# A change to a kernel

A Trainium2 kernel in raw Bass. Each change is traced through the code before it is run; then its result is given, and at the end why.

## The inputs

The reference program's inputs, by name, type and shape:

~~~text
x: float32 [2, 1024, 256]
ctx_1024: float32 [2, 64, 256]
g_xattn: float32 [1]
g_ffn: float32 [1]
L0_xattn_Wq: float32 [256, 16, 64]
L0_xattn_bq: float32 [16, 64]
L0_xattn_Wk: float32 [256, 16, 64]
L0_xattn_bk: float32 [16, 64]
L0_xattn_Wv: float32 [256, 16, 64]
L0_xattn_bv: float32 [16, 64]
L0_xattn_Wo: float32 [16, 64, 256]
L0_xattn_bo: float32 [256]
L0_ffn_W_gate_router: float32 [256, 8]
L0_ffn_expert_bias: float32 [8]
L0_ffn_Wg: float32 [8, 256, 192]
L0_ffn_Wu: float32 [8, 256, 192]
L0_ffn_Wd: float32 [8, 192, 256]
L0_ffn_Wg_s: float32 [256, 192]
L0_ffn_Wu_s: float32 [256, 192]
L0_ffn_Wd_s: float32 [192, 256]
~~~

## The kernel

This version passes the check below. Parts that the changes do not touch are left out, as marked.

~~~python
from contextlib import ExitStack
import concourse.bass as bass
from concourse import mybir
F32 = mybir.dt.float32
F32R = mybir.dt.float32r
I32 = mybir.dt.int32
U32 = mybir.dt.uint32
ALU = mybir.AluOpType
ACT = mybir.ActivationFunctionType
AX_X = mybir.AxisListType.X
P = 128
B, SEQ, D = 2, 1024, 256
KV = 64
H, DH = 16, 64
HP = H // 2
HK = H * KV
KC = D // P
E, F = 8, 192
FH = F // 2
TOKENS = B * SEQ
T = TOKENS // P
TB = SEQ // P
TOPK = 2
SLOT_TILES = (TOKENS * TOPK + E * (P - 1)) // P
Q = SLOT_TILES + 1
RING = 4
TURNS = 2
# ... lines 28 to 35 stand in the diff
ROUTE_EPS = 1e-20
FAR = 8192.0
BIG = 3.0e38
def flamingo_layer(nc, x, ctx_kv, g_xattn, g_ffn, Wq, bq, Wk, bk, Wv, bv, Wo, bo,
                   W_router, expert_bias, Wg, Wu, Wd, Wg_s, Wu_s, Wd_s, out):
    stack = ExitStack()
    with stack:
        def sb(name, shape, dt=F32):
            return stack.enter_context(nc.sbuf_tensor(name, shape, dt))
        def sem(name):
            return stack.enter_context(nc.semaphore(name))
# ... lines 47 to 54 left out
        B_hi, B_lo = [AB[:, :, 1, :].rearrange("p b (c d) -> p b c d", d=D) for AB in (AB_hi, AB_lo)]
        q_sum = sb("q_sum", [P, HP])
# ... lines 57 to 64 stand in the diff
        gates = sb("gates", [P, 2])
        tgate = sb("tgate", [P, 2])
        half_tgf = sb("half_tgf", [P, 1])
# ... lines 68 to 83 left out
        pT_lo = sb("pT_lo", [P, HP, P], F32R)
# ... lines 85 to 90 left out
        silu_first = sb("silu_first", [P, 1])
        rstd2 = sb("rstd2", [P, 1])
        shift2 = sb("shift2", [P, 1])
        xn2 = sb("xn2", [P, KEEP, ROW])
        xn2T_hi = [sb(f"xn2T_hi{q}", [P, KC, P], F32R) for q in range(2)]
        xn2T_lo = [sb(f"xn2T_lo{q}", [P, KC, P], F32R) for q in range(2)]
        tanh_g = sb("tanh_g", [P, F])
# ... lines 98 to 105 stand in the diff
        upper_f = late_hid[:, 0, 0:P]
        upper = sb("upper", [P, P], F32R)
        ones_r = sb("ones_r", [P, P], F32R)
        before = sb("before", [P, E, E])
# ... lines 110 to 117 left out
        mask = sb("mask", [P, T, E], F32R)
        carry = sb("carry", [P, E], F32R)
# ... lines 120 to 130 left out
        tile_off = sb("tile_off", [1, Q])
# ... lines 132 to 138 stand in the diff
        xg = [probs[:, RING * D + k * ROW:RING * D + (k + 1) * ROW] for k in range(RING - 1)]
        xg.append(pT_hi[:, :, :].rearrange("p c s -> p (c s)")[:, 0:ROW].bitcast(F32))
# ... lines 141 to 154 left out
        raw_ds = fb("raw_ds", [FH, 2, D])
# ... lines 156 to 163 left out
        bank = [stack.enter_context(nc.psum_tensor(f"bank{i}", [P, 512], F32)) for i in range(2, 8)]
        scores_ps = stack.enter_context(nc.psum_tensor("scores_ps", [P, HK], F32))
# ... lines 166 to 168 left out
        rank_at, count_ps = route[:, 0:4 * E], route[:, 32:32 + E]
# ... lines 170 to 172 left out
        lhT_ps = pT_ps
        late_ps = [scores_ps[:, 0:512], scores_ps[:, 512:1024], att_ps]
# ... lines 175 to 178 left out
        rows_dram = nc.dram_tensor("rows_dram", [(PAD_TILE + 1) * P, ROW], F32, kind="Internal").ap()
# ... lines 180 to 190 left out
        const_route = sem("const_route")
        route_step = sem("route_step")
# ... lines 193 to 195 left out
        rank_ps_done = sem("rank_ps_done")
# ... lines 197 to 202 stand in the diff
        pads_put = sem("pads_put")
# ... lines 204 to 208 left out
        gathered = [sem(f"gathered{k}") for k in range(RING)]
        scattered = [sem(f"scattered{k}") for k in range(RING)]
# ... lines 211 to 217 left out
        ehT_hi_done = sem("ehT_hi_done")
# ... lines 219 to 225 stand in the diff
        plane1_added = sem("plane1_added")
        late_read = sem("late_read")
# ... lines 228 to 244 left out
        wsh_hi_done = sem("wsh_hi_done")
        wsh_done = sem("wsh_done")
# ... lines 247 to 274 left out
        tanh_done = sem("tanh_done")
# ... lines 276 to 283 stand in the diff
        w_hi_done = sem("w_hi_done")
# ... lines 285 to 287 left out
        GC = HP // NG
        FOLD_JOBS = HP // 2
        B_BANKS = [bank[i] for i in (0, 1, 2, 4, 5)]
# ... lines 291 to 294 left out
        def expert_loop(eng, step):
            turns = (SLOT_TILES - 5 - 2 * RING) // (TURNS * RING)
# ... lines 297 to 315 left out
        def after(eng, s, n):
            if not isinstance(n, int) or n > 0:
                eng.wait_ge(s, n)
        def store(eng, c):
            b, t = c // (TB // 2), 2 * c % TB
            eng.dma_start(out[b, t * P:(t + 2) * P, :].rearrange("(t p) d -> p t d", p=P),
                          x_sb[:, 2 * c:2 * c + 2, :]).then_inc(out_stored, 16)
# ... lines 323 to 335 stand in the diff
            sp.dma_start(ctx_sb[:, :], ctx_kv.rearrange("b s d -> (b s) d")).then_inc(ld_ctx, 16)
# ... lines 337 to 352 left out
            sp.dma_start(raw_sh[:, :, 2 * F:], W_router.rearrange("(k p) e -> p k e", p=P)).then_inc(ld_sh, 16)
# ... lines 354 to 360 stand in the diff
                for half, W in enumerate((Wg, Wu)):
# ... lines 362 to 364 left out
            sp.dma_start(rows_dram[PAD_TILE * P:(PAD_TILE + 1) * P, :], pad_rows[:, :]).then_inc(pads_put, 16)
            for n in range(4):
                if n < 2:
                    sp.wait_ge(w_lo_done, E - 1 + n)
                else:
# ... lines 370 to 376 stand in the diff
            for r in range(KEEP):
                sp.wait_ge(rows_put[r], 16 * TOPK * T // KEEP)
            sp.wait_ge(pads_put, 16 * (E + 1))
            def expert_step(j, k, i):
                n = j + RING
                if k % RING == 0 and in_tiles(n):
                    sp.load(src_regs, tile_src[0:1, bass.ds(n, RING)])
                    sources[:] = [sp.snap(r, min_val=0, max_val=PAD_TILE * P) for r in src_regs]
                if in_tiles(n):
# ... lines 386 to 394 stand in the diff
                sp.wait_ge(scattered[r], 16 * len(range(r, SLOT_TILES, RING)))
            sp.wait_ge(late_added, NB)
# ... lines 397 to 400 left out
        def _(pool):
# ... lines 402 to 407 left out
            nc.gpsimd.affine_select(out=ident[:, :], in_=ident[:, :], compare_op=ALU.not_equal, fill=1.0,
                                    base=0, pattern=[[-1, P]], channel_multiplier=1).then_inc(const_step, 1)
# ... lines 410 to 414 left out
            nc.gpsimd.iota(iota_e[:, :], [[1, E]], base=0, channel_multiplier=0,
                           allow_small_or_imprecise_dtypes=True).then_inc(const_route, 1)
            nc.gpsimd.iota(base_tiles[:, :], [[REGION, E]], base=0, channel_multiplier=0,
                           allow_small_or_imprecise_dtypes=True).then_inc(const_route, 1)
            nc.gpsimd.iota(iota_q[:, :], [[1, Q]], base=0, channel_multiplier=0,
                           allow_small_or_imprecise_dtypes=True).then_inc(const_route, 1)
            nc.gpsimd.memset(xn2[:, :, D:ROW], 0.0).then_inc(pad_ready, 1)
            nc.gpsimd.memset(pad_rows[:, :], 0.0).then_inc(pad_ready, 1)
            pool.wait_ge(pad_ready, 2)
            nc.gpsimd.iota(pair_row[:, :], [[TOPK * P, T]], base=0, channel_multiplier=TOPK,
                           allow_small_or_imprecise_dtypes=True).then_inc(const_route, 1)
# ... lines 426 to 435 stand in the diff
                ts = slice(b * TB, (b + 1) * TB)
                pool.wait_ge(mv1_done, (b + 1) * TB)
                nc.gpsimd.tensor_scalar(ve1[:, ts], mv1[:, ts, 1], LN_EPS, None, ALU.add).then_inc(ln1_step, 1)
# ... lines 439 to 441 left out
                nc.gpsimd.tensor_tensor(shift1[:, ts], mv1[:, ts, 0], rstd1[:, ts], ALU.mult).then_inc(ln1_step, 1)
                pool.wait_ge(ln1_step, 4 * b + 3)
                nc.gpsimd.tensor_scalar(shift1[:, ts], shift1[:, ts], -1.0, 1.0, ALU.mult, ALU.add).then_inc(ln1_step, 1)
# ... lines 445 to 454 left out
            def put_batch(b, part=slice(None)):
                pool.wait_ge(slot_done, b + 1)
                pool.wait_ge(payload_done, b + 1)
                for t in list(range(*BATCHES[b]))[part]:
                    put_rows(t)
# ... lines 460 to 468 left out
            def step(t, q):
# ... lines 470 to 482 left out
                if 2 + E <= t < 6 + E:
                    n = t - 2 - E
                    part = slice(4 * n, 4 * n + 4)
# ... lines 486 to 498 left out
                if t == 12:
                    put_batch(2, slice(0, 2))
                if t == 13:
                    put_batch(2, slice(2, 3))
                if t == 14:
                    put_batch(3, slice(0, 1))
                if t == 15:
# ... lines 506 to 513 stand in the diff
            def expert_step(j, k, i):
                s = j - 2
                ks = (k - 2) % RING
                if in_tiles(s):
                    pool.wait_ge(ycopy_done, s + 1)
                    pool.sem_inc(pool_held, 1)
                    nc.gpsimd.indirect_dma_start(routed_dram[:, :], bass.IndirectOffsetOnAxis(ap=sct_idx[(k - 2) % (2 * RING)][:, 0:1], axis=0),
                                                 y_sb[ks][:, :], None, bounds_check=TOPK * TOKENS - 1,
                                                 oob_is_err=False).then_inc(scattered[ks], 16)
                if isinstance(j, int) and 0 <= j < NB // 2:
# ... lines 524 to 532 stand in the diff
            nc.scalar.activation(tgate[:, :], gates[:, :], ACT.Tanh).then_inc(gates_done, 1)
            act.wait_ge(gates_done, 1)
            nc.scalar.activation(half_tgf[:, :], tgate[:, 1:2], ACT.Copy, scale=0.5).then_inc(gates_done, 1)
            for j in range(HP // 2):
                act.wait_ge(q_beta_done, j + 1)
                for c in (2 * j, 2 * j + 1):
                    nc.scalar.activation(WqT[:, c, :], bank[j][:, (c % 2) * D:(c % 2 + 1) * D], ACT.Identity,
                                         scale=DH ** -0.5, bias=q_beta[:, c:c + 1]).then_inc(wqT_done, 1)
            for kc in range(KC):
                for j in range(FOLD_JOBS):
                    n = kc * FOLD_JOBS + j
                    act.wait_ge(A_ps, n + 1)
                    nc.scalar.activation(fold_cols(A_hi[:, :, kc, :], j), fold_ps(n), ACT.Copy).then_inc(A_hi_done, 1)
            act.wait_ge(ln1_step, 4)
            def B_high(pairs):
                for c in pairs:
                    act.wait_ge(B_ps, c + 1)
                    nc.scalar.activation(B_hi[:, :, c, :], B_BANKS[c % 5][:, :].rearrange("p (b d) -> p b d", b=B),
                                         ACT.Copy, scale=tgate[:, 0:1]).then_inc(B_hi_done, 1)
            def between(t):
# ... lines 553 to 561 stand in the diff
            def gates_of_shared(v):
                act.wait_ge(h_done, v + 1)
                nc.scalar.activation(exp_neg[:, v, :], h_ps[:, 2 * F:2 * F + E], ACT.Exp,
                                     scale=-1.0).then_inc(logit_done, 1)
                after(act, gact_done, v)
                nc.scalar.activation(tanh_g[:, :], h_ps[:, 0:F], ACT.Tanh, scale=0.5).then_inc(tanh_done, 1)
            def second_norm(w):
                act.wait_ge(ln2_step, 4 * w + 4)
                after(act, rows_put[w % KEEP], 16 * TOPK * (w // KEEP))
                nc.scalar.activation(xn2[:, w % KEEP, D + TOPK:D + TOPK + 1], pair_row[:, w:w + 1], ACT.Copy)
                nc.scalar.activation(xn2[:, w % KEEP, 0:D], x_sb[:, w, :], ACT.Identity,
                                     scale=rstd2[:, 0:1], bias=shift2[:, 0:1]).then_inc(xn2_done, 1)
            def high_xn2(w, q):
                act.wait_ge(x2T_done, w + 1)
# ... lines 576 to 586 stand in the diff
                scores_first = t < 2
# ... lines 588 to 592 left out
                if inside(u):
                    act.wait_ge(xT_done, u + 1)
                    after(act, scores_done, u - 1)
                    nc.scalar.activation(xnT_hi[q][:, :, :], xT_ps[:, 0:D].rearrange("p (k s) -> p k s", k=KC),
                                         ACT.Copy).then_inc(xT_hi_done, 1)
# ... lines 598 to 611 left out
                if inside(n):
                    after(act, xT_done, n - 1)
                    nc.scalar.activation(xn[1 - q][:, :], x_sb[:, n, :], ACT.Identity,
                                         scale=rstd1[:, n:n + 1], bias=shift1[:, n:n + 1]).then_inc(xn_done, 1)
# ... lines 616 to 620 left out
                if 2 <= t < 2 + E:
                    e = t - 2
                    act.wait_ge(raw_loaded[q], 32 * (e // 2 + 1))
                    nc.scalar.activation(W_hi[:, KC * e:KC * (e + 1), :], raw_w[q], ACT.Copy).then_inc(w_hi_done, 1)
                if 2 + E <= t < 6 + E:
# ... lines 626 to 629 left out
                    nc.scalar.activation(Wd_hi[:, 4 * n:4 * n + 4, :], raw_d[n % 2][:, :, :], ACT.Copy).then_inc(wd_hi_done, 1)
            token_loop(step, between)
            def late_copy(z):
                act.wait_ge(late_done, z + 1)
# ... lines 634 to 654 stand in the diff
                if in_tiles(n):
                    act.wait_ge(gT_done, n + 1)
                    after(act, eh_done, n - 1)
                    nc.scalar.activation(xnT_hi[(k + 1) % 2][:, :, :], gT_ps[(k + 1) % 2][:, 0:D].rearrange("p (k s) -> p k s", k=KC),
                                         ACT.Copy).then_inc(gT_hi_done, 1)
                if in_tiles(j):
                    act.wait_ge(eh_done, j + 1)
                    after(act, ehid_done, j)
                    nc.scalar.activation(gate_act[:, :], eh_ps[k % 2][:, 0:F], ACT.Silu).then_inc(esilu_done, 1)
                if in_tiles(d):
                    act.wait_ge(ehT_done, d + 1)
# ... lines 666 to 675 stand in the diff
        @block.vector
        def _(dve):
            dve.wait_ge(ctxT_ps, 1)
            nc.vector.tensor_copy(ctxT[:, :, :], bank[0][:, 0:KC * P].rearrange("p (k s) -> p k s", k=KC)).then_inc(ctxT_done, 1)
            nc.vector.tensor_scalar(bias_cols[:, 0:HP], bank[0][:, 256:256 + HP], DH ** -0.5 / D, None, ALU.mult).then_inc(ctxT_done, 1)
            nc.vector.tensor_copy(bias_cols[:, HP:3 * HP], bank[0][:, 256 + HP:256 + 3 * HP]).then_inc(ctxT_done, 1)
            dve.wait_ge(ctxT_done, 3)
            for j in range(HP // 2):
                dve.wait_ge(wqT_ps, j + 1)
                nc.vector.tensor_reduce(q_sum[:, 2 * j:2 * j + 2], bank[j][:, :].rearrange("p (c d) -> p c d", c=2),
                                        AX_X, ALU.add).then_inc(q_sum_done, 1)
# ... lines 687 to 713 left out
            def finish_v():
                dve.wait_ge(zeroed, 3)
                for g in range(NG):
                    dve.wait_ge(kv_ps, NG + g + 1)
                    pairs = slice(g * GC, (g + 1) * GC)
                    for p in range(2):
                        rows = slice(64 * p, 64 * p + 64)
                        nc.vector.tensor_tensor(vT[rows, pairs, :, 64 * p:64 * p + 64],
                                                bank[4 + g][rows, :].rearrange("q (c b k) -> q c b k", b=B, k=KV),
                                                bias_cols[rows, 2 * HP + g * GC:2 * HP + (g + 1) * GC].unsqueeze(2).unsqueeze(3)
                                                .to_broadcast([64, GC, B, KV]), ALU.add).then_inc(kv_done, 1)
            def B_low(pairs):
                for c in pairs:
                    dve.wait_ge(B_hi_done, c + 1)
                    nc.vector.scalar_tensor_tensor(out=B_lo[:, :, c, :],
                                                   in0=B_BANKS[c % 5][:, :].rearrange("p (b d) -> p b d", b=B),
                                                   scalar=tgate[:, 0:1], in1=B_hi[:, :, c, :].bitcast(F32),
                                                   op0=ALU.mult, op1=ALU.subtract).then_inc(B_done, 1)
            def shared_low():
# ... lines 733 to 741 stand in the diff
            def chain(ins):
                steps[0] += 1
                ins.then_inc(route_step, 1)
                dve.wait_ge(route_step, steps[0])
            def choose(b):
                a, z = BATCHES[b]
                g = z - a
                part = score_at[:, 0:g * E].rearrange("p (t e) -> p t e", e=E)
                first = e_at[:, 0:g * TOPK].rearrange("p (t k) -> p t k", k=TOPK)
                dve.wait_ge(logit_done, z)
                chain(nc.vector.tensor_scalar(part, exp_neg[:, a:z, :], 1.0, None, ALU.add))
                chain(nc.vector.reciprocal(part, part))
                chain(nc.vector.tensor_tensor(choice[:, 0:g, :], part,
                                              expert_b[:, :].unsqueeze(1).to_broadcast([P, g, E]), ALU.add))
                for t in range(g):
                    largest = nc.vector.max(top[:, t, :], choice[:, t, :])
                chain(largest)
                for t in range(g):
                    index = nc.vector.max_index(top_e[:, t, :], top[:, t, :], choice[:, t, :])
                chain(index)
                nc.vector.tensor_tensor(first[:, :, 0], top_e[:, 0:g, 0], top_e[:, 0:g, 1], ALU.min)
                chain(nc.vector.tensor_tensor(first[:, :, 1], top_e[:, 0:g, 0], top_e[:, 0:g, 1], ALU.max))
                chain(nc.vector.tensor_tensor(hot[:, a:z, :, :], iota_e[:, :].unsqueeze(1).unsqueeze(1).to_broadcast([P, g, TOPK, E]),
                                              first.unsqueeze(3).to_broadcast([P, g, TOPK, E]), ALU.is_equal))
                r = a % KEEP
                n = min(g, KEEP - r)
                after(dve, rows_put[(z - 1) % KEEP], 16 * TOPK * ((z - 1) // KEEP))
                put = nc.vector.tensor_copy(xn2[:, r:r + n, D:D + TOPK], first[:, 0:n, :])
                if n < g:
                    put = nc.vector.tensor_copy(xn2[:, 0:g - n, D:D + TOPK], first[:, n:g, :])
                put.then_inc(payload_done, 1)
                with nc.allow_low_precision(reason="sums of zeros and ones"):
# ... lines 774 to 780 stand in the diff
                g = z - a
                rank = rank_at[:, 0:g * E].rearrange("p (t e) -> p t e", e=E)
                dve.wait_ge(rank_ps_done, b + 1)
                chain(nc.vector.tensor_tensor(hot_val[:, a:z, :, :], hot[:, a:z, :, :],
                                              rank.unsqueeze(2).to_broadcast([P, g, TOPK, E]), ALU.mult))
                with nc.allow_low_precision(reason="row numbers, whole and under 2 ** 15"):
                    nc.vector.tensor_reduce(slot_i[:, a:z, :], hot_val[:, a:z, :, :], AX_X, ALU.add).then_inc(slot_done, 1)
                if last:
                    return
                dve.wait_ge(mask_done, b + 1)
                chain(nc.vector.tensor_reduce(part_ps, mask[:, a:z, :].bitcast(F32).rearrange("p t e -> p e t"), AX_X, ALU.add))
# ... lines 792 to 797 stand in the diff
                chain(nc.vector.tensor_tensor(tiles_ps, ctiles_ps, base_tiles[:, :], ALU.subtract))
                chain(nc.vector.tensor_tensor(start_prod[:, :, :], before[:, :, :],
# ... lines 800 to 806 stand in the diff
                chain(nc.vector.tensor_tensor(tile_gap[:, :, :], cmp_ps[0:1, :, :],
                                              gap[0:1, :].unsqueeze(1).to_broadcast([1, Q, E]), ALU.mult))
                chain(nc.vector.tensor_reduce(tile_off[:, :], tile_gap[:, :, :], AX_X, ALU.add))
                chain(nc.vector.tensor_tensor(tile_off[:, :], tile_off[:, :], iota_q[0:1, :], ALU.add))
                nc.vector.tensor_scalar(tile_src[:, :], tile_off[:, :], float(PAD_TILE), float(P), ALU.min,
                                        ALU.mult).then_inc(tile_src_done, 1)
                chain(nc.vector.tensor_reduce(tile_e[:, :], cmp_ps, AX_X, ALU.add))
# ... lines 814 to 819 stand in the diff
                                               op0=ALU.add, op1=ALU.mult).then_inc(gact_done, 1)
                dve.wait_ge(gact_done, v + 1)
                nc.vector.tensor_tensor(late_hid[:, v, :], gate_act[:, :], h_ps[:, F:2 * F], ALU.mult).then_inc(hid_done, 1)
            def low_xn2(w, q):
# ... lines 824 to 835 stand in the diff
                dve.wait_ge(xn_done, t + 1)
                nc.vector.tensor_tensor(x_sb[:, t, :], att_ps[:, 0:D], x_sb[:, t, :], ALU.add).then_inc(x2_done, 1)
                dve.wait_ge(x2_done, t + 1)
                after(dve, mv2_done, t)
# ... lines 840 to 843 left out
            def step(t, q):
# ... lines 845 to 856 left out
                if inside(t):
                    for h in range(2):
                        dve.wait_ge(pT_hi_done, 2 * t + h + 1)
                        nc.vector.tensor_tensor(pT_lo[:, 4 * h:4 * h + 4, :], pT_ps[h][:, :].rearrange("p (c s) -> p c s", c=4),
                                                pT_hi[:, 4 * h:4 * h + 4, :].bitcast(F32), ALU.subtract).then_inc(pT_lo_done, 1)
                if inside(m):
                    dve.wait_ge(exp_done, m + 1)
                    after(dve, inv_done, m)
                    nc.vector.tensor_reduce(row_sum[:, :], prob[1 - q][:, :].rearrange("p (h k) -> p h k", k=KV),
                                            AX_X, ALU.add).then_inc(sum_done, 1)
                    dve.wait_ge(sum_done, m + 1)
                    after(dve, norm_done, m)
                    nc.vector.reciprocal(row_inv[:, :], row_sum[:, :]).then_inc(inv_done, 1)
                if t == -1:
                    B_low(range(HP // 2, HP))
# ... lines 872 to 877 stand in the diff
                    dve.wait_ge(scores_done, u + 1)
                    after(dve, sub_done, u)
# ... lines 880 to 882 left out
                if inside(u):
                    dve.wait_ge(max_done, u + 1)
                    after(dve, pT_done, 2 * t + 2)
                    nc.vector.tensor_tensor(prob[q][:, :].rearrange("p (h k) -> p h k", k=KV), sc,
                                            row_max[:, :].unsqueeze(2).to_broadcast([P, H, KV]),
                                            ALU.subtract).then_inc(sub_done, 1)
                for b, (_, z) in enumerate(BATCHES):
                    if z + 1 == t:
# ... lines 891 to 916 stand in the diff
            def pick():
                chain(nc.vector.tensor_tensor(hot_val[:, :, :, :], hot[:, :, :, :],
                                              score[:, :, :].unsqueeze(2).to_broadcast([P, T, TOPK, E]), ALU.mult))
                chain(nc.vector.tensor_reduce(picked[:, :, :], hot_val[:, :, :, :], AX_X, ALU.add))
# ... lines 921 to 927 left out
            def expert_step(j, k, i):
# ... lines 929 to 945 left out
                if in_tiles(n):
                    after(dve, scattered[kn], 16 * ring_turn(j, k, i, 1 - RING))
                    nc.vector.scalar_tensor_tensor(out=sct_idx[ki][:, :], in0=xg[kn][:, D:D + 1], scalar=tile_e[:, bass.ds(n, 1)],
                                                   in1=xg[kn][:, D + TOPK:D + TOPK + 1], op0=ALU.not_equal,
                                                   op1=ALU.add).then_inc(sct_idx_done, 1)
                if in_tiles(c):
                    dve.wait_ge(ey_done, c + 1)
                    after(dve, scattered[kc], 16 * ring_turn(j, k, i, -2))
                    nc.vector.tensor_copy(y_sb[kc][:, :], ey_ps[k % 2][:, 0:D]).then_inc(ycopy_done, 1)
                if in_tiles(d):
                    dve.wait_ge(ehT_hi_done, d + 1)
                    nc.vector.tensor_tensor(hT_lo[:, :, :], ehT_ps[kx][0:FH, 0:2 * P].rearrange("p (k s) -> p k s", k=2),
                                            hT_hi[:, :, :].bitcast(F32), ALU.subtract).then_inc(ehT_lo_done, 1)
            expert_loop(dve, expert_step)
# ... lines 960 to 981 stand in the diff
        def _(pe):
# ... lines 983 to 988 left out
            def project(W_sb, loaded):
                for g in range(NG):
                    pe.wait_ge(*loaded[g])
                    for c in range(g * GC, (g + 1) * GC):
                        for k in range(KC):
                            mm = nc.tensor.matmul(bank[4 + g][:, (c % GC) * P:(c % GC + 1) * P],
# ... lines 995 to 997 left out
            for j in range(HP // 2):
                if j % NG == 0:
                    pe.wait_ge(ld_q[j // NG], 16)
                for c in (2 * j, 2 * j + 1):
                    for k in range(KC):
                        mm = nc.tensor.transpose(bank[j][:, (c % 2) * D + k * P:(c % 2) * D + (k + 1) * P],
# ... lines 1004 to 1006 left out
            for kc in range(KC):
                for j in range(FOLD_JOBS):
# ... lines 1009 to 1012 left out
                    for c in (2 * j, 2 * j + 1):
                        mm = nc.tensor.matmul(fold_bank(n)[:, (c % 2) * 256:(c % 2) * 256 + 256],
# ... lines 1015 to 1021 left out
            def fold_v():
                pe.wait_ge(kv_done, 4 * NG)
                for c in range(HP):
                    after(pe, B_done, c - 4)
                    for b in range(B):
# ... lines 1027 to 1029 left out
                        mm = nc.tensor.matmul(B_BANKS[c % 5][:, b * D:(b + 1) * D], vT[:, c, b, :], Wo_sb[:, c, :],
                                              start=(c > 0), stop=True)
                    mm.then_inc(B_ps, 1)
            def between(t):
# ... lines 1034 to 1040 stand in the diff
                nc.tensor.matmul(out_ap, a_hi, b_hi, start=first, stop=False)
                nc.tensor.matmul(out_ap, a_hi, b_lo, start=False, stop=False)
                return nc.tensor.matmul(out_ap, a_lo, b_hi, start=False, stop=last)
            def shared_up(v, q):
                pe.wait_ge(x2T_lo_done, v + 1)
                after(pe, hid_done, v)
                after(pe, logit_done, v)
                for k in range(KC):
                    mm = split_product(h_ps[:, 0:2 * F + E], xn2T_hi[q][:, k, :], xn2T_lo[q][:, k, :],
                                       Wsh_hi[:, k, :], Wsh_lo[:, k, :], k == 0, k == KC - 1)
# ... lines 1051 to 1067 stand in the diff
                pe.wait_ge(mask_done, b + 1)
                pe.wait_ge(carry_done, b + 1)
                nc.tensor.matmul(rank_at[:, 0:g * E], upper[:, :], mask[:, a:z, :].rearrange("p t e -> p (t e)"),
                                 start=True, stop=False, skip_group_check=True)
                for n in range(1, g):
                    nc.tensor.matmul(rank_at[:, n * E:g * E], ones_r[:, :], mask[:, a:z - n, :].rearrange("p t e -> p (t e)"),
                                     start=False, stop=False, skip_group_check=True)
                nc.tensor.matmul(rank_at[:, 0:g * E], ones_r[:, :], carry[:, :].unsqueeze(1).to_broadcast([P, g, E]),
                                 start=False, stop=True, skip_group_check=True).then_inc(rank_ps_done, 1)
            def transpose_xn2(w):
                pe.wait_ge(xn2_done, w + 1)
                pe.wait_ge(xT_lo_done, min(w + 4, T))
                for k in range(KC):
                    mm = nc.tensor.transpose(xT_ps[:, k * P:(k + 1) * P], xn2[:, w % KEEP, k * P:(k + 1) * P], ident[:, :])
                mm.then_inc(x2T_done, 1)
            def attention(t):
                after(pe, x2_done, t)
                b = t // TB
                for c in range(HP):
                    if c % 4 == 0:
                        pe.wait_ge(pT_lo_done, 2 * t + c // 4 + 1)
                    mm = split_product(att_ps[:, 0:D], pT_hi[:, c, :], pT_lo[:, c, :],
# ... lines 1090 to 1092 left out
            def step(t, q):
                u, v, w = t + 2, t - 2, t - 1
                if inside(u):
# ... lines 1096 to 1098 left out
                    for k in range(KC):
                        mm = nc.tensor.transpose(xT_ps[:, k * P:(k + 1) * P], xn[q][:, k * P:(k + 1) * P], ident[:, :])
# ... lines 1101 to 1103 left out
                if inside(t):
                    pe.wait_ge(norm_done, t + 1)
                    for h in range(2):
                        after(pe, pT_lo_done, 2 * t - 1 + h)
                        for c in range(4):
                            mm = nc.tensor.transpose(pT_ps[h][:, c * P:(c + 1) * P],
                                                     prob[q][:, (4 * h + c) * P:(4 * h + c + 1) * P], ident[:, :])
                        mm.then_inc(pT_done, 1)
# ... lines 1112 to 1117 stand in the diff
                    pe.wait_ge(xT_lo_done, u + 1)
                    after(pe, sub_done, u)
                    b = u // TB
                    for half in range(2):
                        cols = slice(half * 512, half * 512 + 512)
                        acc = scores_ps[:, cols]
                        for k in range(KC):
                            mm = split_product(acc, xnT_hi[q][:, k, :], xnT_lo[q][:, k, :],
                                               A_hi[:, b, k, cols], A_lo[:, b, k, cols], k == 0, k == KC - 1)
                    mm.then_inc(scores_done, 1)
# ... lines 1128 to 1132 left out
            rank(4)
            shared_up(T - 2, T % 2)
            pe.wait_ge(pT_lo_done, 2 * T)
            late_transpose(0)
# ... lines 1137 to 1153 stand in the diff
            late_down(NB - 1)
# ... lines 1155 to 1157 left out
            pe.wait_ge(late_read, NB)
            row_regs = [pe.alloc_register(f"row{r}") for r in range(2 * RING)]
            rows = []
            def expert_step(j, k, i):
# ... lines 1162 to 1170 left out
                if in_tiles(n):
                    after(pe, gathered[kn], 16 * (ring_turn(j, k, i, 1) + 1))
                    after(pe, gT_lo_done, n - 1)
                    for c in range(KC):
                        mm = nc.tensor.transpose(gT_ps[(k + 1) % 2][:, c * P:(c + 1) * P], xg[kn][:, c * P:(c + 1) * P], ident[:, :])
# ... lines 1176 to 1223 left out
~~~

## The check

Each version is built for the chip and then run in the instruction-level simulator with its race detector on. The run must end, and the outputs must be finite and agree with the reference within bounds. A version can fail by a data race, a semaphore race, a deadlock, NaN or inf, wrong values, a read of memory that it has not written, or a refusal by the build. The simulator fills memory that was never written with NaN and refuses most reads of bytes that still belong to an earlier tile. The race detector takes semaphore waits and drains, with what follows from them, as order. Queue order serves between TensorE's matmuls and transposes, except in the row-tile case below; on another engine it does not order a compute instruction's write after an earlier compute instruction's read, whatever the distance. It also counts as data races, when nothing orders them, two engines on one PSUM bank and 32-partition quadrant, reads included; two matmuls from different row tiles of one tiling mode into one bank and quadrant; and two Pool instructions in which different Q7 cores both read or both write the same 16 partitions, the cores being counted from each operand's start partition. A wait on an engine's compute instruction covers its earlier compute instructions. Most reads of SBUF or PSUM bytes last written under another tensor's name are refused, padding included.

## Change 1, to the kernel above

~~~diff
--- before.py
+++ after.py
@@ -28,8 +28,10 @@
 ROW = D + 4
 REGION = T + 1
 PAD_TILE = E * REGION
-BATCHES = [(0, 4), (4, 7), (7, 10), (10, 12), (12, 14), (14, 16)]
-NB = 12
+BATCHES = [(0, 4), (4, 7), (7, 10), (10, 12), (12, 14), (14, 15), (15, 16)]
+COUNTED = 3
+PAD_ROWS = T - BATCHES[COUNTED][1] + 1
+NB = 11
 PLANE = 4
 KEEP = 8
 LN_EPS = 1e-5
@@ -57,8 +59,8 @@
         q_beta = sb("q_beta", [P, HP])
         Wsh_hi = sb("Wsh_hi", [P, KC, 2 * F + E], F32R)
         Wsh_lo = sb("Wsh_lo", [P, KC, 2 * F + E], F32R)
-        Wds_hi = sb("Wds_hi", [FH, 2, D], F32R)
-        Wds_lo = sb("Wds_lo", [FH, 2, D], F32R)
+        Wds = sb("Wds", [FH, 2, D])
+        lhT = [sb(f"lhT{q}", [FH, 2, P]) for q in range(2)]
         ident = sb("ident", [P, P])
         bo_row = sb("bo_row", [1, D])
         half_row = sb("half_row", [1, P])
@@ -98,8 +100,7 @@
         gate_act = sb("gate_act", [P, F])
         hid = sb("hid", [P, F])
         late_hid = sb("late_hid", [P, T, F])
-        lhT_hi, lhT_lo = [[pT_lo[0:FH, 4 * q + 2 * n:4 * q + 2 * n + 2, :] for q in range(2)] for n in range(2)]
-        hT_hi, hT_lo = lhT_hi[0], lhT_lo[0]
+        hT_hi, hT_lo = [pT_lo[0:FH, 2 * n:2 * n + 2, :] for n in range(2)]
         iota_e = sb("iota_e", [P, E])
         iota_q = sb("iota_q", [P, Q])
         base_tiles = sb("base_tiles", [P, E])
@@ -132,7 +133,8 @@
         tile_src = sb("tile_src", [1, Q], I32)
         tile_row = sb("tile_row", [1, RING + Q + RING], I32)
         pad_row = sb("pad_row", [1, E], I32)
-        low_tiles = sb("low_tiles", [1, 1], I32)
+        low_turns = sb("low_turns", [1, RING], I32)
+        ring_ahead = sb("ring_ahead", [1, RING])
         pad_rows = sb("pad_rows", [P, ROW])
         sct_idx = [sb(f"sct_idx{k}", [P, 1], I32) for k in range(2 * RING)]
         y_sb = [probs[:, k * D:(k + 1) * D] for k in range(RING)]
@@ -197,6 +199,7 @@
         slot_done = sem("slot_done")
         carry_done = sem("carry_done")
         count_ps_done = sem("count_ps_done")
+        pads_ps_done = sem("pads_ps_done")
         pad_row_done = sem("pad_row_done")
         pad_ready = sem("pad_ready")
         rows_put = [sem(f"rows_put{r}") for r in range(KEEP)]
@@ -219,7 +222,7 @@
         ehT_lo_done = sem("ehT_lo_done")
         ey_done = sem("ey_done")
         ycopy_done = sem("ycopy_done")
-        low_tiles_done = sem("low_tiles_done")
+        low_turns_done = sem("low_turns_done")
         plane0_loaded = [sem(f"plane0_loaded{c}") for c in range(T // PLANE)]
         plane1_loaded = [sem(f"plane1_loaded{c}") for c in range(CHUNKS)]
         plane0_added = sem("plane0_added")
@@ -276,8 +279,7 @@
         gact_done = sem("gact_done")
         hid_done = sem("hid_done")
         lhT_ps_done = sem("lhT_ps_done")
-        lhT_hi_done = sem("lhT_hi_done")
-        lhT_lo_done = sem("lhT_lo_done")
+        lhT_done = sem("lhT_done")
         late_done = sem("late_done")
         late_added = sem("late_added")
         raw_loaded = [sem("raw_loaded0"), sem("raw_loaded1")]
@@ -323,13 +325,14 @@
         def load_plane(eng, k, t, n, loaded):
             rows = routed_dram[t * TOPK * P:(t + n) * TOPK * P, :].rearrange("(t p k) d -> p t k d", p=P, k=TOPK)
             eng.dma_start(plane[k][:, t:t + n, :], rows[:, :, k, :]).then_inc(loaded, 16)
-        def put_pads(eng, part):
-            regs = [eng.alloc_register(f"pad{r}") for r in range(E // 2)]
+        def put_pads(eng):
+            regs = [eng.alloc_register(f"pad{r}") for r in range(E)]
             eng.wait_ge(pad_row_done, 1)
-            eng.load(regs, pad_row[0:1, part * E // 2:(part + 1) * E // 2])
+            eng.load(regs, pad_row[0:1, :])
             for r in regs:
-                at = eng.snap(r, min_val=0, max_val=(PAD_TILE - 1) * P)
-                eng.dma_start(rows_dram[bass.ds(at, P), :], pad_rows[:, :]).then_inc(pads_put, 16)
+                at = eng.snap(r, min_val=0, max_val=(PAD_TILE - PAD_ROWS) * P)
+                eng.dma_start(rows_dram[bass.ds(at, PAD_ROWS * P), :].rearrange("(p r) d -> p r d", r=PAD_ROWS),
+                              pad_rows[:, :].unsqueeze(1).to_broadcast([P, PAD_ROWS, ROW])).then_inc(pads_put, 16)
         block = stack.enter_context(nc.Block())
         @block.sync
         def _(sp):
@@ -354,7 +357,8 @@
             sp.dma_start(raw_ds[:, :, :], Wd_s.rearrange("(k p) d -> p k d", p=FH)).then_inc(ld_sh, 16)
             sp.dma_start(x_sb[:, TB:T, :], x[1].rearrange("(t p) d -> p t d", p=P)).then_inc(ld_x[1], 16)
             sp.wait_ge(B_done, HP)
-            sp.wait_ge(wsh_done, 2)
+            sp.wait_ge(wsh_done, 1)
+            sp.wait_ge(wsh_hi_done, 2)
             for e in range(E):
                 q = e % 2
                 after(sp, w_lo_done, e - 1)
@@ -370,7 +374,7 @@
                     sp.wait_ge(wd_lo_done, n - 1)
                 sp.dma_start(raw_d[n % 2][:, :, :],
                              Wd[2 * n:2 * n + 2].rearrange("e (k p) d -> p (e k) d", p=FH)).then_inc(ld_d[n % 2], 16)
-            put_pads(sp, 0)
+            put_pads(sp)
             src_regs = [sp.alloc_register(f"src{r}") for r in range(RING)]
             sources = []
             sp.wait_ge(tile_src_done, 1)
@@ -386,9 +390,11 @@
                     after(sp, sct_idx_done, j + 1)
                     sp.dma_start(xg[k % RING][:, :], rows_dram[bass.ds(sources[k % RING], P), :]).then_inc(gathered[k % RING], 16)
             expert_loop(sp, expert_step)
-            sp.wait_ge(low_tiles_done, 1)
-            low_rows = sp.value_load(low_tiles[0:1, 0:1], min_val=TOKENS // P + RING, max_val=SLOT_TILES + RING)
-            sp.wait_ge(ycopy_done, low_rows)
+            sp.wait_ge(low_turns_done, 1)
+            turns = [sp.value_load(low_turns[0:1, r:r + 1], min_val=16 * (TOKENS // P // RING), max_val=16 * (SLOT_TILES // RING + 1))
+                     for r in range(RING)]
+            for r in range(RING):
+                sp.wait_ge(scattered[r], turns[r])
             for c in range(T // PLANE):
                 load_plane(sp, 0, c * PLANE, PLANE, plane0_loaded[c])
             for r in range(RING):
@@ -426,10 +432,12 @@
             nc.gpsimd.memset(pad_rows[:, D + TOPK:D + TOPK + 1], FAR).then_inc(pad_ready, 1)
             nc.gpsimd.iota(before[:, :, :], [[-1, E], [1, E]], base=0, channel_multiplier=0,
                            allow_small_or_imprecise_dtypes=True).then_inc(const_route, 1)
+            nc.gpsimd.iota(ring_ahead[:, :], [[-1, RING]], base=RING - 1, channel_multiplier=0,
+                           allow_small_or_imprecise_dtypes=True).then_inc(const_route, 1)
             nc.gpsimd.memset(tile_row[:, :], 0).then_inc(const_route, 1)
             nc.gpsimd.memset(ones_r[:, :].bitcast(F32), 1.0).then_inc(const_route, 1)
             nc.gpsimd.memset(upper_f, 1.0).then_inc(const_route, 1)
-            pool.wait_ge(const_route, 8)
+            pool.wait_ge(const_route, 9)
             nc.gpsimd.affine_select(out=upper_f, in_=upper_f, compare_op=ALU.is_gt, fill=0.0,
                                     base=0, pattern=[[1, P]], channel_multiplier=-1).then_inc(const_route, 1)
             def norm_factors(b):
@@ -506,8 +514,10 @@
                     put_batch(3, slice(1, 2))
             token_loop(step, between)
             second_norm(T - 1)
+            pool.wait_ge(pads_put, 16 * (E + 1))
             put_batch(4)
             put_batch(5)
+            put_batch(6)
             def late_add(z):
                 pool.wait_ge(late_read, z + 1)
                 nc.gpsimd.tensor_tensor(x_sb[:, z, :], late_out[:, z, :], x_sb[:, z, :], ALU.add).then_inc(late_added, 1)
@@ -524,9 +534,6 @@
                     late_add(2 * j)
                     late_add(2 * j + 1)
             expert_loop(pool, expert_step)
-            for s in range(SLOT_TILES - RING, SLOT_TILES):
-                pool.wait_ge(scattered[s % RING], 16 * (s // RING + 1))
-                pool.sem_inc(ycopy_done, 1)
         @block.scalar
         def _(act):
             act.wait_ge(ld_misc, 64)
@@ -553,9 +560,9 @@
                 if t == -2:
                     act.wait_ge(ld_sh, 64)
                     nc.scalar.activation(Wsh_hi[:, :, :], raw_sh[:, :, :], ACT.Copy).then_inc(wsh_hi_done, 1)
-                    nc.scalar.activation(Wds_hi[:, :, :], raw_ds[:, :, :], ACT.Copy, scale=half_tgf[0:FH, 0:1]).then_inc(wsh_hi_done, 1)
+                    nc.scalar.activation(Wds[:, :, :], raw_ds[:, :, :], ACT.Copy, scale=half_tgf[0:FH, 0:1]).then_inc(wsh_hi_done, 1)
                 if t == 0:
-                    act.wait_ge(const_route, 9)
+                    act.wait_ge(const_route, 10)
                     nc.scalar.activation(upper[:, :], upper_f, ACT.Copy).then_inc(upper_done, 1)
                 if t == 3:
                     act.wait_ge(ln1_step, 8)
@@ -576,11 +583,11 @@
                 after(act, h_done, w - 1)
                 nc.scalar.activation(xn2T_hi[q][:, :, :], xT_ps[:, 0:D].rearrange("p (k s) -> p k s", k=KC),
                                      ACT.Copy).then_inc(x2T_hi_done, 1)
-            def late_high(z):
+            def late_hidden(z):
                 act.wait_ge(lhT_ps_done, z + 1)
                 after(act, late_done, z - 1)
-                nc.scalar.activation(lhT_hi[z % 2][:, :, :], lhT_ps[z % 2][0:FH, 0:2 * P].rearrange("p (k s) -> p k s", k=2),
-                                     ACT.Copy).then_inc(lhT_hi_done, 1)
+                nc.scalar.activation(lhT[z % 2][:, :, :], lhT_ps[z % 2][0:FH, 0:2 * P].rearrange("p (k s) -> p k s", k=2),
+                                     ACT.Copy).then_inc(lhT_done, 1)
             def step(t, q):
                 u, v, m, w, n = t + 2, t - 2, t + 1, t - 1, t + 3
                 folding = t == -1
@@ -634,21 +641,15 @@
                 nc.scalar.activation(late_out[:, z, :], late_ps[z % 3][:, 0:D], ACT.Copy).then_inc(late_read, 1)
             gates_of_shared(T - 2)
             second_norm(T - 1)
-            late_high(0)
+            late_hidden(0)
             high_xn2(T - 1, (T - 1) % 2)
-            late_high(1)
-            late_high(2)
+            late_hidden(1)
             late_copy(0)
             gates_of_shared(T - 1)
-            late_high(3)
-            late_copy(1)
-            late_high(4)
-            late_copy(2)
-            put_pads(act, 1)
-            for z in range(5, NB):
-                late_high(z)
-                late_copy(z - 2)
-            late_copy(NB - 2)
+            nc.scalar.activation(silu_first[:, :], half_tgf[:, :], ACT.Silu)
+            for z in range(2, NB):
+                late_hidden(z)
+                late_copy(z - 1)
             late_copy(NB - 1)
             def expert_step(j, k, i):
                 n, d = j + 1, j - 1
@@ -666,10 +667,9 @@
                     after(act, ey_done, d)
                     nc.scalar.activation(hT_hi[:, :, :], ehT_ps[(k + 1) % 2][0:FH, 0:2 * P].rearrange("p (k s) -> p k s", k=2),
                                          ACT.Copy).then_inc(ehT_hi_done, 1)
-            nc.scalar.activation(silu_first[:, :], half_tgf[:, :], ACT.Silu)
             expert_loop(act, expert_step)
             for z in range(NB, T):
-                late_high(z)
+                late_hidden(z)
             for c in range(T // 2):
                 act.wait_ge(plane1_added, 2 * (c + 1))
                 store(act, c)
@@ -733,9 +733,6 @@
                 dve.wait_ge(wsh_hi_done, 1)
                 nc.vector.tensor_tensor(Wsh_lo[:, :, :], raw_sh[:, :, :], Wsh_hi[:, :, :].bitcast(F32),
                                         ALU.subtract).then_inc(wsh_done, 1)
-                dve.wait_ge(wsh_hi_done, 2)
-                nc.vector.scalar_tensor_tensor(out=Wds_lo[:, :, :], in0=raw_ds[:, :, :], scalar=half_tgf[0:FH, 0:1],
-                                               in1=Wds_hi[:, :, :].bitcast(F32), op0=ALU.mult, op1=ALU.subtract).then_inc(wsh_done, 1)
             dve.wait_ge(gates_done, 2)
             dve.wait_ge(const_step, 5)
             steps = [0]
@@ -774,7 +771,7 @@
                     nc.vector.tensor_reduce(mask[:, a:z, :], hot[:, a:z, :, :].rearrange("p t k e -> p t e k"),
                                             AX_X, ALU.add).then_inc(mask_done, 1)
             def pad_rows_at():
-                dve.wait_ge(count_ps_done, 1)
+                dve.wait_ge(pads_ps_done, 1)
                 nc.vector.tensor_copy(pad_row[:, :], count_ps[0:1, :]).then_inc(pad_row_done, 1)
             def place(b, last=False):
                 a, z = BATCHES[b]
@@ -792,6 +789,7 @@
                 nc.vector.tensor_tensor(carry[:, :], part_ps, carry[:, :].bitcast(F32), ALU.add).then_inc(carry_done, 1)
                 dve.wait_ge(carry_done, b + 2)
             def tables():
+                dve.wait_ge(count_ps_done, 1)
                 chain(nc.vector.tensor_scalar(count_i[:, :], count_ps, float(P - 1), None, ALU.add))
                 chain(nc.vector.tensor_scalar(count_i[:, :], count_i[:, :], P.bit_length() - 1, None, ALU.logical_shift_right))
                 chain(nc.vector.tensor_copy(ctiles_ps, count_i[:, :]))
@@ -800,7 +798,6 @@
                                               tiles_ps.unsqueeze(1).to_broadcast([P, E, E]), ALU.mult))
                 chain(nc.vector.tensor_reduce(start_f[:, :], start_prod[:, :, :], AX_X, ALU.add))
                 chain(nc.vector.tensor_tensor(end_ps, tiles_ps, start_f[:, :], ALU.add))
-                nc.vector.tensor_scalar(low_tiles[:, :], start_f[0:1, E - 1:E], float(RING), None, ALU.add).then_inc(low_tiles_done, 1)
                 nc.vector.tensor_scalar(gap[:, :], tiles_ps, -1.0, float(REGION), ALU.mult, ALU.add)
                 chain(nc.vector.tensor_tensor(cmp_ps, iota_q[:, :].unsqueeze(2).to_broadcast([P, Q, E]),
                                               end_ps.unsqueeze(1).to_broadcast([P, Q, E]), ALU.is_ge))
@@ -814,6 +811,9 @@
                 chain(nc.vector.tensor_scalar(tile_e[:, :], tile_e[:, :], float(E - 1), None, ALU.min))
                 nc.vector.tensor_scalar(tile_row[:, RING:RING + Q], tile_e[0:1, :], float(KC), None,
                                         ALU.mult).then_inc(tile_row_done, 1)
+                chain(nc.vector.tensor_scalar(low_turns[:, :], ring_ahead[:, :], start_f[0:1, E - 1:E], None, ALU.add))
+                nc.vector.tensor_scalar(low_turns[:, :], low_turns[:, :], RING.bit_length() - 1, 4, ALU.logical_shift_right,
+                                        ALU.logical_shift_left).then_inc(low_turns_done, 1)
             def hidden(v):
                 dve.wait_ge(tanh_done, v + 1)
                 nc.vector.scalar_tensor_tensor(out=gate_act[:, :], in0=tanh_g[:, :], scalar=1.0, in1=h_ps[:, 0:F],
@@ -824,12 +824,9 @@
                 dve.wait_ge(x2T_hi_done, w + 1)
                 nc.vector.tensor_tensor(xn2T_lo[q][:, :, :], xT_ps[:, 0:D].rearrange("p (k s) -> p k s", k=KC),
                                         xn2T_hi[q][:, :, :].bitcast(F32), ALU.subtract).then_inc(x2T_lo_done, 1)
-            def late_low(z):
-                dve.wait_ge(lhT_hi_done, z + 1)
-                nc.vector.tensor_tensor(lhT_lo[z % 2][:, :, :], lhT_ps[z % 2][0:FH, 0:2 * P].rearrange("p (k s) -> p k s", k=2),
-                                        lhT_hi[z % 2][:, :, :].bitcast(F32), ALU.subtract).then_inc(lhT_lo_done, 1)
             def late_add(z):
                 dve.wait_ge(late_done, z + 1)
+                dve.wait_ge(plane0_added, z + 1)
                 nc.vector.tensor_tensor(x_sb[:, z, :], late_ps[z % 3][:, 0:D], x_sb[:, z, :], ALU.add).then_inc(late_read, 1)
             def second_norm(t):
                 dve.wait_ge(att_done, t + 1)
@@ -872,6 +869,8 @@
                 for b, (_, z) in enumerate(BATCHES):
                     if z + 2 == t:
                         place(b)
+                        if b == COUNTED:
+                            pad_rows_at()
                 if inside(v):
                     hidden(v)
                 if inside(u):
@@ -891,26 +890,21 @@
                         choose(b)
                 if inside(t):
                     second_norm(t)
-            dve.wait_ge(const_route, 9)
+            dve.wait_ge(const_route, 10)
             dve.wait_ge(ld_misc, 64)
             chain(nc.vector.tensor_scalar(before[:, :, :], before[:, :, :], 0.0, None, ALU.is_lt))
             nc.vector.tensor_copy(carry[:, :], base_tiles[:, :]).then_inc(carry_done, 1)
             dve.wait_ge(carry_done, 1)
             token_loop(step)
             place(4)
+            choose(5)
             hidden(T - 2)
-            late_low(0)
             low_xn2(T - 1, (T - 1) % 2)
-            late_low(1)
-            late_low(2)
-            choose(5)
-            late_low(3)
-            pad_rows_at()
-            place(5, last=True)
+            place(5)
+            choose(6)
+            place(6, last=True)
             tables()
             hidden(T - 1)
-            for z in range(4, NB):
-                late_low(z)
             def scores_again():
                 chain(nc.vector.tensor_scalar(score[:, :, :], exp_neg[:, :, :], 1.0, None, ALU.add))
                 chain(nc.vector.reciprocal(score[:, :, :], score[:, :, :]))
@@ -960,22 +954,19 @@
             def add_low(c):
                 dve.wait_ge(plane0_loaded[c], 16)
                 for t in range(c * PLANE, (c + 1) * PLANE):
-                    dve.wait_ge(late_read, max(T - RING, t + 1))
                     nc.vector.scalar_tensor_tensor(out=x_sb[:, t, :], in0=plane[0][:, t, :], scalar=weight[:, t, 0:1],
                                                    in1=x_sb[:, t, :], op0=ALU.mult, op1=ALU.add).then_inc(plane0_added, 1)
             dve.wait_ge(late_added, NB)
+            for c in range(T // PLANE):
+                add_low(c)
             for z in range(NB, T):
-                late_low(z)
-                if z < NB + T // PLANE - 1:
-                    add_low(z - NB)
-                if z > NB:
-                    late_add(z - 1)
-            late_add(T - 1)
-            add_low(T // PLANE - 1)
+                late_add(z)
             for c in range(CHUNKS):
                 dve.wait_ge(plane1_loaded[c], 16)
                 for t in (2 * c, 2 * c + 1):
                     dve.wait_ge(plane0_added, t + 1)
+                    if t >= NB:
+                        dve.wait_ge(late_read, t + 1)
                     nc.vector.scalar_tensor_tensor(out=x_sb[:, t, :], in0=plane[1][:, t, :], scalar=weight[:, t, 1:2],
                                                    in1=x_sb[:, t, :], op0=ALU.mult, op1=ALU.add).then_inc(plane1_added, 1)
         @block.tensor
@@ -1034,7 +1025,8 @@
                 if t == 0:
                     pe.wait_ge(B_done, HP)
                 if t == 2:
-                    pe.wait_ge(wsh_done, 2)
+                    pe.wait_ge(wsh_done, 1)
+                    pe.wait_ge(wsh_hi_done, 2)
                 if t == 2:
                     pe.wait_ge(upper_done, 1)
             def split_product(out_ap, a_hi, a_lo, b_hi, b_lo, first, last):
@@ -1051,17 +1043,21 @@
                 mm.then_inc(h_done, 1)
             def late_transpose(z):
                 pe.wait_ge(hid_done, z + 1)
-                after(pe, lhT_lo_done, z - 1)
+                after(pe, lhT_done, z - 1)
                 for k in range(2):
                     mm = nc.tensor.transpose(lhT_ps[z % 2][0:FH, k * P:(k + 1) * P], late_hid[:, z, k * FH:(k + 1) * FH], ident[:, :])
                 mm.then_inc(lhT_ps_done, 1)
             def late_down(z):
-                pe.wait_ge(lhT_lo_done, z + 1)
+                pe.wait_ge(lhT_done, z + 1)
                 after(pe, late_read, z - 2)
                 for k in range(2):
-                    mm = split_product(late_ps[z % 3][:, 0:D], lhT_hi[z % 2][:, k, :], lhT_lo[z % 2][:, k, :],
-                                       Wds_hi[:, k, :], Wds_lo[:, k, :], k == 0, k == 1)
+                    mm = nc.tensor.matmul(late_ps[z % 3][:, 0:D], lhT[z % 2][:, k, :], Wds[:, k, :], start=(k == 0), stop=(k == 1))
                 mm.then_inc(late_done, 1)
+            def count(tiles, done):
+                mm = nc.tensor.matmul(count_ps, ones_r[:, :], carry[:, :], start=True, stop=False)
+                for t in tiles:
+                    mm = nc.tensor.matmul(count_ps, ones_r[:, :], mask[:, t, :], start=False, stop=t == tiles[-1])
+                mm.then_inc(done, 1)
             def rank(b):
                 a, z = BATCHES[b]
                 g = z - a
@@ -1112,6 +1108,8 @@
                 for b, (_, z) in enumerate(BATCHES):
                     if z + 2 == t:
                         rank(b)
+                        if b == COUNTED:
+                            count(range(*BATCHES[b]), pads_ps_done)
                 if inside(v):
                     shared_up(v, q)
                 if inside(u):
@@ -1137,17 +1135,15 @@
             late_transpose(1)
             transpose_xn2(T - 1)
             late_down(0)
+            rank(5)
+            shared_up(T - 1, (T - 1) % 2)
             late_transpose(2)
-            shared_up(T - 1, (T - 1) % 2)
             late_down(1)
             pe.wait_ge(x2_done, T)
             late_transpose(3)
             late_down(2)
-            rank(5)
-            nc.tensor.matmul(count_ps, ones_r[:, :], carry[:, :], start=True, stop=False)
-            for t in range(*BATCHES[5]):
-                mm = nc.tensor.matmul(count_ps, ones_r[:, :], mask[:, t, :], start=False, stop=t == T - 1)
-            mm.then_inc(count_ps_done, 1)
+            rank(6)
+            count(range(*BATCHES[6]), count_ps_done)
             for z in range(4, NB):
                 late_transpose(z)
                 late_down(z - 1)
~~~

### Trace

1. Diff inventory, in order.
- Constants: BATCHES goes from 6 to 7 entries, the last two being (14,15) and (15,16). COUNTED=3, PAD_ROWS=16-12+1=5, NB 12→11.
- SBUF: Wds and lhT become plain fp32; Wds_hi/lo and lhT_hi/lo go. low_turns [1,4] int32 and ring_ahead [1,4] are added.
- Semaphores: pads_ps_done, low_turns_done and lhT_done are added.
- SP: put_pads takes 8 registers and 5-tile writes; Wsh waits are split; the plane-0 gate now waits on scattered[r].
- Pool: iota ring_ahead, const_route 8→9, a pads_put wait before put_batch(4), put_batch(6); the ycopy_done tail goes.
- ACT: late_hidden replaces late_high, with reordered calls and the Silu preload moved.
- DVE: Wds_lo and late_low go; pad_rows_at waits on pads_ps_done and runs after place(3); tables waits on count_ps_done; low_turns is computed; the tail is reordered.
- PE: one fp32 matmul per half in late_down; count() is called after rank(3) and after rank(6).

2. Pad coverage. After batch 3, twelve token tiles are counted. The remaining four can add up to 512 rows per expert; 5*128=640 pad rows start at the current count, which also covers the partial last tile. The start is at most region base + 1536 rows of a 2176-row region, so 1536+640=2176 fits exactly. Later real rows must land after the pads: `pool.wait_ge(pads_put, 16 * (E + 1))` =144, met by 8 writes plus the fixed pad tile, stands before put_batch(4). Batches 0 to 3 lie below the pad start, so no overlap there.

3. Could that Pool wait hang? SP reaches put_pads after the Wd loads, whose waits are on W_lo and Wd_lo work from earlier tiles. pad_row_done comes from DVE at step 14 and needs pads_ps_done from PE at step 14. Nothing in this chain needs put_batch(4). It closes.

4. low_turns. SLOT_TILES=(4096+1016)//128=39. Tile slots s<start with s%4=r number floor((start+3-r)/4), and `ring_ahead` holds 3,2,1,0. For start=16 every r gives 4, so 64, the stated minimum. For start=39: r=0 gives 10 → 160 and r=3 gives 9 → 144, both reachable. The first chosen expert is the lower index, at most 6, so its rows lie in tiles before start_f[E-1].

5. Can the wait on scattered[r] be met by mixed increments? Scatter s+4 needs ycopy_done, and its copy first does `after(dve, scattered[kc], 16 * ring_turn(...))`, covering the previous use of that slot. One DMA per semaphore is in flight, so multiples of 16 are unambiguous.

6. Tail of x_sb. Pool adds z 0..10 through late_added=11, and DVE waits on that before add_low. For z=11..15 ACT no longer copies; DVE's late_add waits for late_done and plane0_added, then increments late_read. The plane-1 add waits `late_read, t + 1` for t≥11. PE late_down(z) waits for late_read≥z-2, supplied by ACT's copies or by preceding late_adds, which DVE reaches without PE's later tiles. No cycle.

7. lhT. ACT writes lhT[z%2] after lhT_ps_done z+1 and late_done z-1, so the use by z-2 has finished. PE reads after lhT_done z+1 and overwrites lhT_ps[z%2] only after lhT_done z-1. Both matmul operands are fp32 and Wds is written before wsh_hi_done 2. It closes.

8. Final batches. choose(5) waits logit_done 15, choose(6) 16. PE rank(5) needs mask_done 6 and carry_done 6 (from place(4)), neither dependent on shared_up(15). rank(6) needs carry_done 7, from place(5). The counts agree.

9. PE count() after rank(3), step t=14. rank(3) ends with `nc.tensor.matmul(rank_at[:, 0:g * E], ...).then_inc(rank_ps_done, 1)`, taking rank_ps_done to 4. Only then come three more matmuls: count_ps += ones_r·carry, ones_r·mask[10], ones_r·mask[11], and pads_ps_done becomes 1. By `rank_at, count_ps = route[:, 0:4 * E], route[:, 32:32 + E]` the outputs are route columns 0..31 and 32..39, all 128 partitions.

10. What may DVE do meanwhile? At t=14 it calls place(3), then pad_rows_at(). place(3) waits `rank_ps_done, 4` and then multiplies hot by `rank`, reading route columns 0..15. Does anything order this read against the count matmuls? The increment covers PE work up to rank's last matmul, not what follows. The only wait on pads_ps_done stands in pad_rows_at, after place. The other waits in place (route_step, mask_done 4, carry_done 5) are on DVE's own work.

11. So PE may write route columns 32..39 while DVE reads columns 0..15 in the same bank and quadrants. The Trainium skill's PSUM page says a different address in the same bank × quadrant still collides between engines. Could the slices straddle a bank? Forty fp32 columns are 160 bytes; the allocation of route is in left-out lines, so a second pair is worth finding.

12. Second pair, in SBUF and independent of banks. place(3) has last=False, so it goes on to `nc.vector.tensor_tensor(carry[:, :], part_ps, carry[:, :].bitcast(F32), ALU.add)`. PE's count reads `carry[:, :]` as its moving operand after the rank_ps_done increment. DVE's write waits on rank_ps_done 4, its own chain and mask_done; none follows the count matmul. This is a write with no order after PE's read. Batches 0, 1, 2, 4 and 5 have no count behind rank, so their carry update is covered.

13. The last batch repeats the PSUM half. rank(6) increments rank_ps_done to 7, then count(…, count_ps_done) writes count_ps; place(6, last=True) reads rank_at on rank_ps_done 7. `dve.wait_ge(count_ps_done, 1)` is now at the head of tables(), after place. Before the change pad_rows_at waited on count_ps_done ahead of place(5), ordering it; that wait moved away.

14. Weighing. Pads, turn counts, late tiles and batch semaphores hold. The unordered pair at step 14 exists on every schedule: DVE's read of route and write of carry against PE's count matmuls, before any output is finished. Wrong pad positions would be only its consequence in time. The forecast is a data race, first at place(3), with a PSUM bank conflict among its pairs.

Verdict before the run: it fails with a data race (chance of passing: 4 in 100).

### Result

The version failed with a data race.

~~~text
PsumBankConflict: PSUM bank conflict (core 0): DVE READ(bank7) and the earlier PE WRITE(bank7) both use PSUM bank 5, partitions 0-31, and nothing orders them: the earlier instruction is PE instruction #882 and engine DVE is only synchronized with PE instructions through #879.
Prior Instruction I-4231 :  PE Matmult out=[dt.float32@bank7_set+32:[[512, 128], [1, 8]]] in=[dt.float32r@mask_set+88:[[128, 128], [1, 8]], dt.float32r@ones_r_set:[[128, 128], [1, 128]]] start_tensor_calc=False stop_tensor_calc=True tile_size=(128, 128) tile_position=(0, 0)  update:S[pads_ps_done]++1
Current Instruction I-2487 : DVE TensorTensor wait:S[rank_ps_done]>=4 out=[dt.float32@hot_val_set+160:[[256, 128], [1, 32]]] in=[dt.float32@hot_set+160:[[256, 128], [1, 32]], dt.float32@bank7_set:[[512, 128], [8, 2], [0, 2], [1, 8]]] op=AluOpType.mult  update:S[route_step]++1
~~~

## Trying a fix

Steps 9 to 13 found this. PE #880 to #882 are the three matmuls of `count` after `rank(3)`, while DVE's read of bank7 waits only for `rank_ps_done` 4, which is PE #879. Calling `pad_rows_at()` first supplies `pads_ps_done` ahead of that read and the `carry` write; `place(6)` needs `count_ps_done`.

~~~diff
--- before.py
+++ after.py
@@ -869,7 +869,7 @@
                 for b, (_, z) in enumerate(BATCHES):
                     if z + 2 == t:
-                        place(b)
                         if b == COUNTED:
                             pad_rows_at()
+                        place(b)
                 if inside(v):
                     hidden(v)
@@ -903,4 +903,5 @@
             place(5)
             choose(6)
+            dve.wait_ge(count_ps_done, 1)
             place(6, last=True)
             tables()
~~~

Both placements that follow a count now start behind its last matmul, so the bank and `carry` are free. PE's count needs nothing from the delayed `place`, so no cycle appears. The next `rank(4)` waits for `mask_done` 5, a later DVE result that covers the read of `count_ps`. The remaining risk is a second fault in the pad writes, the turn counts or the reordered tail, which the early stop may have hidden. Chance of passing: 82 in 100.

The patched version deadlocked.

~~~text
DeadlockException: Deadlock detected!
simulate(): machine quiescent with 13 timeline(s) still parked — deadlock:
  The program has branches, so an instruction said to be still to come may never run.
  Core 0: SP is stuck at I-448 (DMACopy, kernel.py:327): late_added (Sem228) is 10 and must be >= 11. Everything found on this core that adds to it has run; PL I-876 (TensorTensor, kernel.py:523) is the last in program order.
  Core 0: DVE is stuck at I-3015 (EventSemaphore, just before kernel.py:958): late_added (Sem228) is 10 and must be >= 11. Everything found on this core that adds to it has run; PL I-876 (TensorTensor, kernel.py:523) is the last in program order.
[cut]
~~~

### A second try, on top of the first

The first fault is gone: the race no longer stops the run, and a deadlock that it hid now shows. `late_added` is 10 while SP and DVE wait for 11, which is `NB` after the change. The only printed source of that semaphore is Pool's `late_add`, called in pairs under `0 <= j < NB // 2`. With `NB` at 12 that gave j 0 to 5 and twelve additions. With `NB = 11` the quotient is 5, so j stops at 4 and tiles 0 to 9 are added. Tile 10, which ACT copies through `late_copy(NB - 1)`, is never added, contrary to step 6. The repair has to supply that one addition without touching tile 11, which DVE adds itself. Lowering the awaited count would lose tile 10's contribution. The pair therefore becomes a range that stops at `NB`.

~~~diff
--- before.py
+++ after.py
@@ -531,7 +531,7 @@
                                                  y_sb[ks][:, :], None, bounds_check=TOPK * TOKENS - 1,
                                                  oob_is_err=False).then_inc(scattered[ks], 16)
-                if isinstance(j, int) and 0 <= j < NB // 2:
-                    late_add(2 * j)
-                    late_add(2 * j + 1)
+                if isinstance(j, int) and 0 <= j < (NB + 1) // 2:
+                    for z in range(2 * j, min(2 * j + 2, NB)):
+                        late_add(z)
             expert_loop(pool, expert_step)
         @block.scalar
~~~

Pool now adds tiles 0 to 10, so `late_added` reaches 11 and both waits pass. The addition at j = 5 waits for `late_read` 11, which ACT supplies before its expert loop, and j = 5 was a plain number when `NB` was 12. The risk left is the tail: tile 11 now starts it, in `lhT_ps[1]` and `late_ps[2]`, and the PE lines that free those banks are left out. Chance of passing: 70 in 100.

The patched version passed the check.

The run confirms that with both patches the race and the deadlock are gone; the patched version was not run on a chip. Both faults are cured. The patch gives up the overlap of `place(3)` and `place(6)` with the count matmuls. The wait left at the head of `tables()` is now redundant but harmless. The wait before `place(6, last=True)` was not run alone. No further place to mend shows in the printed code.

## Why change 1 failed

The deciding rule is in the check text: two engines on one PSUM bank and 32-partition quadrant, reads included, count as a data race when nothing orders them; the PSUM page of the Trainium skill says that a different address in the same bank and quadrant still collides. A semaphore raised by one matmul says nothing of the matmuls issued after it.

Before the change no count ran inside the token loop, and `pad_rows_at()` waited for `count_ps_done` ahead of `place(5, last=True)`, which returns before it updates `carry`.

The second fault falls under another rule: a wait for a count ends only if the code issues that many increments. The waits use `NB`, while the calls came in pairs under `NB // 2`. An even `NB` of 12 made the two agree; 11 does not.

A chip would be exposed to the first fault too: the same page gives a hardware error and wrong read data when such accesses overlap. Whether they overlap in time here is not run.

The trace in hindsight. The forecast was right. Steps 9 to 11 decided it, and the message names that pair. Its bank 5 settles step 11's doubt about the left-out allocation of `route`.

Step 6 is false: "Pool adds z 0..10 through late_added=11". The test `0 <= j < NB // 2` admits j=0..4, so z=0..9. "No cycle" missed a hang behind the race, which the first try's run showed. Step 14's "late tiles ... hold" falls with it.

The second places named, the `carry` write in step 12 and batch 6 in step 13, follow from the code. The patched version has neither.

To carry over. When matmuls are added behind one that raises a semaphore, check that the other engine's next access to the PSUM bank and quadrants they write, or write to their operands, is ordered behind the added matmuls, by their own increment, by one on a later compute instruction or drain of TensorE, or by one that follows from either. When a wait is moved into a later helper, check what ran under it before. When a count changes from even to odd, recount every loop that takes its items in pairs.
